# A change to a kernel

A Trainium2 kernel in raw Bass. Each change is traced through the code before it is run; then its result is given, and at the end why.

## The inputs

From the reference program:

~~~python
kernel_name = 'mk_adaln_d1_jaxref_r4_69b49a'
~~~

The reference program's inputs, by name, type and shape:

~~~text
L0_attn_out: float32 [4, 2048, 256]
L0_attn_Ww: float32 [256, 256]
L0_attn_Wr: float32 [256, 256]
L0_attn_decay: float32 [4]
L0_attn_log_alpha: float32 [4]
L0_ffn_w1_w: float32 [1024, 256]
L0_ffn_w1_s: float32 [1024]
L0_ffn_w2_w: float32 [1024, 256]
L0_ffn_w2_s: float32 [1024]
L0_ffn_h1_w: float32 [1024, 1024]
L0_ffn_h1_s: float32 [1024]
L0_ffn_h2_w: float32 [1024, 1024]
L0_ffn_h2_s: float32 [1024]
L0_ffn_w3_w: float32 [256, 1024]
L0_ffn_w3_s: float32 [256]
L0_c: float32 [4, 256]
L0_wmod: float32 [256, 1536]
~~~

## The kernel

This version passes the check below. Parts that the changes do not touch are left out, as marked.

~~~python
from contextlib import ExitStack
import numpy as np
import concourse.bass as bass
from concourse import mybir
F32 = mybir.dt.float32
F32R = mybir.dt.float32r
I32 = mybir.dt.int32
ACT = mybir.ActivationFunctionType
ALU = mybir.AluOpType
AX = mybir.AxisListType
P = 128
B, T, D = 4, 2048, 256
H, DH, C = 4, 64, 64
HID = 1024
KT = D // P
HK = HID // P
NB = 2
NG = B // NB
NP = NB * (H // 2)
STEPS = (T // P) * NG
TOK = NB * P
LEVELS = 6
HB = C // 2
EPS = 1e-5
# ... lines 25 to 28 left out
BLOCKS = BLK_W3 + HK * KT
SLOT = 8
SLOTS = BLOCKS // SLOT
STAGES = 4
EARLY = 2 * STAGES
CO_ID, CO_EYE = 0, P
CO_MASK = CO_EYE + HB
CO_UP = CO_MASK + LEVELS * C
CO_DIST = CO_UP + C
CO_TURN = CO_DIST + 1
CO_ROW = CO_TURN + P
CO_BLK = CO_ROW + P
CO_E = CO_BLK + 2
CO_N = CO_E + 1
# ... lines 43 to 62 left out
def selectors():
    return np.repeat(np.eye(B, dtype=np.float32), P, axis=1)
def half(k):
    return slice(C * k, C * k + C)
def adaln_block(nc, x, wts, wv, wr, wmod, cT, scales, s3, decay, const, sel, out):
    pow_dram = nc.dram_tensor("decay_powers", (H, P), F32, kind="Internal").ap()
    with ExitStack() as ctx:
        def sb(name, shape, dt=F32, c=ctx):
            return c.enter_context(nc.sbuf_tensor(name, [P] + list(shape), dt))
        def sem(name):
            return ctx.enter_context(nc.semaphore(name))
        def sems(name, n):
            return [sem(f"{name}{i}") for i in range(n)]
        duo = [ctx.enter_context(nc.psum_tensor(f"duo{i}", [P, 2, 512], F32)) for i in range(2)]
        solo = [ctx.enter_context(nc.psum_tensor(f"solo{i}", [P, 512], F32)) for i in range(2)]
        mlp = [ctx.enter_context(nc.psum_tensor(f"mlp{i}", [P, 512], F32)) for i in range(2)]
        w_hi = sb("w_hi", [BLOCKS, P], F32R)
        wv_sb = sb("wv_sb", [KT, D])
        wr_sb = sb("wr_sb", [KT, D])
        con = sb("con", [CO_N])
        scale_sb = sb("scale_sb", [4, HK])
        mods = sb("mods", [B, 4, D])
# ... lines 85 to 89 left out
        head_decay = sb("head_decay", [H // 2, 2, C])
        tail_decay = sb("tail_decay", [H])
        chunk_decay = sb("chunk_decay", [H // 2])
        minus_half = sb("minus_half", [NB * H])
        flag_i = sb("flag_i", [1], I32)
        state = [sb(f"state{g}", [NP, DH]) for g in range(NG)]
        rT = [sb(f"rT{g}", [NP, P + 1]) for g in range(NG)]
        xin = sb("xin", [NB, D])
        x_in = sem("x_in")
        decay_in, const_in, c_in, small_in, wst_in = sem("decay_in"), sem("const_in"), sem("c_in"), sem("small_in"), sems("wst_in", STAGES)
        hi_done, diff_done, row_done, gate_done, spread = sem("hi_done"), sem("diff_done"), sem("row_done"), sem("gate_done"), sems("spread", 2)
        exp_ready, gamma_mid, gamma_ready, pow_ready = sem("exp_ready"), sem("gamma_mid"), sem("gamma_ready"), sem("pow_ready")
        pow_turned, pow_row, pow_out, pow_in, pow_full = sem("pow_turned"), sem("pow_row"), sem("pow_out"), sem("pow_in"), sem("pow_full")
        flag_col, flag_row, flag_max, flag_set = sem("flag_col"), sem("flag_row"), sem("flag_max"), sem("flag_set")
        silu_done, mod_full, mod_spread, col_full = sem("silu_done"), sem("mod_full"), sem("mod_spread"), sem("col_full")
        pool_done = sem("pool_done")
        with ExitStack() as tmp:
            wst = [sb(f"wst{s}", [SLOT * P], F32, tmp) for s in range(STAGES)]
            diff = sb("diff", [SLOT * P], F32, tmp)
            wmod_sb = sb("wmod_sb", [KT, 6 * D], F32, tmp)
            cT_sb = sb("cT_sb", [KT, B], F32, tmp)
            scT = sb("scT", [KT, B], F32, tmp)
            s3_sb = sb("s3_sb", [D], F32, tmp)
            sel_sb = sb("sel_sb", [B, P], F32, tmp)
            row = sb("row", [4, D], F32, tmp)
            sgn = sb("sgn", [2, D], F32, tmp)
            mag = sb("mag", [2, D], F32, tmp)
            NPAIR = H // 2
            dec = sb("dec", [NPAIR + H + NPAIR], F32, tmp)
            gam = sb("gam", [NPAIR + H + NPAIR], F32, tmp)
            edec = sb("edec", [NPAIR + H + NPAIR], F32, tmp)
            powers = sb("powers", [H], F32, tmp)
            pow_row_sb = sb("pow_row_sb", [P], F32, tmp)
            hank = sb("hank", [H, C], F32, tmp)
            slot_diff = sb("slot_diff", [SLOTS], F32, tmp)
            any_diff = sb("any_diff", [1], F32, tmp)
            row_diff = sb("row_diff", [1], F32, tmp)
            DEC_PAIR, DEC_ALL, DEC_ALPHA = slice(0, NPAIR), slice(NPAIR, NPAIR + H), slice(NPAIR + H, NPAIR + H + NPAIR)
            with nc.Block() as block:
                @block.sync
                def _(sp):
                    sp.dma_start(dec[:], decay).then_inc(decay_in, 16)
                    sp.dma_start(con[:], const).then_inc(const_in, 16)
                    sp.dma_start(xin[:], x[0:NB, 0:P, :].rearrange("b p d -> p b d")).then_inc(x_in, 16)
                    for s in range(STAGES):
                        sp.dma_start(wst[s][:], wts[s]).then_inc(wst_in[s], 16)
                    def load_slot(u, s):
                        sp.wait_ge(diff_done, u - STAGES + 1)
                        src = wts[u] if isinstance(u, int) else wts[bass.ds(u, 1)].rearrange("a p n -> (a p) n")
                        sp.dma_start(wst[s][:], src).then_inc(wst_in[s], 16)
                    with sp.Fori(1, SLOTS // STAGES) as i:
                        for s in range(STAGES):
                            load_slot(STAGES * i + s, s)
                    for u in range(SLOTS // STAGES * STAGES, SLOTS):
                        load_slot(u, u % STAGES)
                @block.scalar
                def _(act):
                    for dst, src in ((cT_sb[:], cT), (wmod_sb[:], wmod)):
                        act.dma_start(dst, src).then_inc(c_in, 16)
                    for dst, src in ((s3_sb[0:B], s3), (sel_sb[0:B], sel.rearrange("b (a p) -> b a p", p=P)), (scale_sb[:], scales),
                                     (wv_sb[:], wv), (wr_sb[:], wr)):
                        act.dma_start(dst, src).then_inc(small_in, 16)
                    act.wait_ge(c_in, 2 * 16)
                    act.activation(scT[:], cT_sb[:], ACT.Silu).then_inc(silu_done, 1)
                    act.wait_ge(pow_row, 1)
                    act.dma_start(pow_dram, pow_row_sb[0:H, :]).then_inc(pow_out, 16)
                    act.wait_ge(pow_out, 16)
                    for c in range(2):
                        shifted = bass.AP(pow_dram.tensor, pow_dram.offset, [[1, C], [P, H], [1, C]])
                        act.dma_start(hank[half(c)], shifted).then_inc(pow_in, 16)
                    def high(u, s, i):
                        act.wait_ge(wst_in[s], 16 * i + 16)
                        act.copy(w_hi[:, bass.ds(SLOT * u, SLOT), :], wst[s][:].rearrange("p (b n) -> p b n", n=P)).then_inc(hi_done, 1)
                    def rest():
                        for b in range(B):
                            act.wait_ge(mod_spread, b + 1)
                            act.copy(mods[:, b, 0:2, :], duo[b % 2][:, 0, :].rearrange("p (k d) -> p k d", k=2)).then_inc(spread[0], 1)
                    with act.Fori(0, EARLY // STAGES) as i:
                        for s in range(STAGES):
                            high(STAGES * i + s, s, i)
                    rest()
                    with act.Fori(EARLY // STAGES, SLOTS // STAGES) as i:
                        for s in range(STAGES):
                            high(STAGES * i + s, s, i)
                    for u in range(SLOTS // STAGES * STAGES, SLOTS):
                        high(u, u % STAGES, u // STAGES)
                @block.gpsimd
                def _(pool):
                    pool.wait_ge(decay_in, 16)
                    pool.wait_ge(const_in, 16)
                    pool.tensor_scalar(edec[:, 0:NPAIR + H], dec[:, 0:NPAIR + H], -1.0, None, ALU.mult).then_inc(pool_done, 1)
                    pool.tensor_copy(edec[:, DEC_ALPHA], dec[:, DEC_ALPHA]).then_inc(pool_done, 1)
                    pool.memset(chunk_decay[:], float(C)).then_inc(pool_done, 1)
                    pool.wait_ge(pool_done, 3)
                    pool.tensor_tensor(gam[:], con[:, CO_E:CO_E + 1].to_broadcast([P, 2 * NPAIR + H]), edec[:], ALU.pow).then_inc(exp_ready, 1)
                    pool.wait_ge(gamma_ready, 1)
                    pool.tensor_tensor(powers[:], gam[:, DEC_ALL], con[:, CO_DIST:CO_DIST + 1].to_broadcast([P, H]), ALU.pow).then_inc(pow_ready, 1)
                    pool.tensor_tensor(chunk_decay[:], gam[:, DEC_PAIR], chunk_decay[:], ALU.pow)
                    pool.memset(minus_half[:], -0.5)
                    for g in range(NG):
                        pool.memset(state[g][:], 0.0)
                        pool.memset(rT[g][:], 0.0)
                @block.vector
                def _(dve):
                    dve.wait_ge(exp_ready, 1)
                    dve.tensor_scalar(gam[:, 0:NPAIR + H], gam[:, 0:NPAIR + H], 1.0, None, ALU.add).then_inc(gamma_mid, 1)
                    dve.wait_ge(gamma_mid, 1)
                    dve.reciprocal(gam[:, 0:NPAIR + H], gam[:, 0:NPAIR + H]).then_inc(gamma_ready, 1)
                    dve.wait_ge(pow_turned, 1)
                    dve.tensor_copy(pow_row_sb[0:H, :], solo[1][0:H, 0:P]).then_inc(pow_row, 1)
                    def differs(u, s):
                        dve.wait_ge(hi_done, u + 1)
                        if not isinstance(u, int) or u > 0:
                            dve.wait_ge(diff_done, u)
                        dve.scalar_tensor_tensor(diff[:], wst[s][:], 1.0,
                                                 w_hi[:, bass.ds(SLOT * u, SLOT), :].bitcast(F32).rearrange("p b n -> p (b n)"),
                                                 ALU.mult, ALU.not_equal, accum_out=slot_diff[:, bass.ds(u, 1)]).then_inc(diff_done, 1)
                    def tables():
                        dve.wait_ge(pow_full, 2)
                        near_pow = solo[0][:, 0:H * C].rearrange("p (k n) -> p k n", n=C)
                        for k in range(LEVELS):
                            m = con[:, CO_MASK + k * C:CO_MASK + (k + 1) * C]
                            dve.tensor_tensor(level_mask[:, k].rearrange("p e q n -> p (e q) n"), near_pow, m.unsqueeze(1).to_broadcast([P, H, C]), ALU.mult)
                        up = con[:, CO_UP:CO_UP + C].unsqueeze(1).to_broadcast([P, NPAIR, C])
                        for e in range(2):
                            for b in range(NB):
                                dve.tensor_tensor(intra_mask[:, e, b], near_pow[:, e * NPAIR:(e + 1) * NPAIR, :], up, ALU.mult)
                            dve.tensor_copy(tail_decay[:].rearrange("p (q e) -> p e q", e=2)[:, e, :], near_pow[:, e * NPAIR:(e + 1) * NPAIR, C - 1])
                            for c in range(2):
                                row_pow = solo[1][half(e), e * NPAIR * C:(e + 1) * NPAIR * C].rearrange("p (q n) -> p q n", n=C)
                                dve.tensor_copy(head_decay[half(e), :, c, :], row_pow)
                    def modulation():
                        lo_bank, mid_bank, hi_bank = duo[0][0:B, 0, :], duo[0][0:B, 1, :], duo[1][0:B, 0, :]
                        dve.wait_ge(mod_full, 1)
                        dve.tensor_copy(row[0:B, 0, :], lo_bank[:, 0:D])
                        dve.tensor_scalar(row[0:B, 1, :], lo_bank[:, D:2 * D], 1.0, None, ALU.add)
                        dve.tensor_copy(row[0:B, 2, :], mid_bank[:, 0:D])
                        dve.tensor_copy(row[0:B, 3, :], hi_bank[:, D:2 * D]).then_inc(row_done, 1)
                        g = row[0:B, 2:4, :]
                        dve.wait_ge(row_done, 1)
                        dve.tensor_scalar(sgn[0:B], g, 0.0, 2.0, ALU.is_ge, ALU.mult)
                        dve.scalar_tensor_tensor(mag[0:B], g, -1.0, g, ALU.mult, ALU.max).then_inc(gate_done, 1)
                        dve.wait_ge(gate_done, 1)
                        dve.tensor_scalar(sgn[0:B], sgn[0:B], -1.0, None, ALU.add)
                        dve.tensor_scalar(mag[0:B], mag[0:B], 0.25, None, ALU.max).then_inc(gate_done, 1)
                        dve.wait_ge(gate_done, 2)
                        dve.tensor_tensor(g, mag[0:B], sgn[0:B], ALU.mult).then_inc(gate_done, 1)
                        dve.wait_ge(gate_done, 3)
                        dve.wait_ge(small_in, 5 * 16)
                        dve.tensor_tensor(row[0:B, 3, :], row[0:B, 3, :], s3_sb[0:B, :], ALU.mult).then_inc(gate_done, 1)
                        dve.wait_ge(col_full, 1)
                        for k in range(KT):
                            dve.tensor_copy(sbm[:, k, :], mlp[0][:, B * k:B * k + B])
                            dve.tensor_scalar(cb1[:, k, :], mlp[0][:, B * (KT + k):B * (KT + k + 1)], 1.0, None, ALU.add)
                    def rest():
                        for b in range(B):
                            dve.wait_ge(mod_spread, b + 1)
                            dve.tensor_copy(mods[:, b, 2:4, :], duo[b % 2][:, 1, :].rearrange("p (k d) -> p k d", k=2)).then_inc(spread[1], 1)
                        for h in range(NPAIR):
                            dve.tensor_scalar(wr_sb[:, h, :], wr_sb[:, h, :], gam[:, NPAIR + H + h:NPAIR + H + h + 1], None, ALU.mult)
                    modulation()
                    for u in range(STAGES):
                        differs(u, u)
                    tables()
                    with dve.Fori(1, EARLY // STAGES) as i:
                        for s in range(STAGES):
                            differs(STAGES * i + s, s)
                    rest()
                    with dve.Fori(EARLY // STAGES, SLOTS // STAGES) as i:
                        for s in range(STAGES):
                            differs(STAGES * i + s, s)
                    for u in range(SLOTS // STAGES * STAGES, SLOTS):
                        differs(u, u % STAGES)
                    dve.wait_ge(diff_done, SLOTS)
                    dve.tensor_reduce(any_diff[:], slot_diff[:], AX.X, ALU.max).then_inc(flag_col, 1)
                    dve.wait_ge(flag_row, 1)
                    dve.tensor_reduce(row_diff[0:1, :], mlp[1][0:1, 0:P], AX.X, ALU.max).then_inc(flag_max, 1)
                    dve.wait_ge(flag_max, 1)
                    dve.tensor_scalar(flag_i[0:1, :], row_diff[0:1, :], 0.0, None, ALU.is_gt).then_inc(flag_set, 1)
                @block.tensor
                def _(pe):
                    pe.wait_ge(pow_ready, 1)
                    pe.transpose(solo[1][0:H, 0:P], powers[:], con[:, CO_ID:CO_ID + P]).then_inc(pow_turned, 1)
                    pe.wait_ge(silu_done, 1)
                    for i, bank in enumerate((duo[0][0:B, 0, :], duo[0][0:B, 1, :], duo[1][0:B, 0, :])):
                        for k in range(KT):
                            mm = pe.matmul(bank, scT[:, k, :], wmod_sb[:, k, 2 * D * i:2 * D * (i + 1)], start=k == 0, stop=k == KT - 1)
                    mm.then_inc(mod_full, 1)
                    for q in range(2 * KT):
                        for k in range(KT):
                            mm = pe.matmul(mlp[0][:, B * q:B * q + B], wmod_sb[:, k, 3 * D + q * P:3 * D + (q + 1) * P],
                                           scT[:, k, :], start=k == 0, stop=k == KT - 1)
                    mm.then_inc(col_full, 1)
                    pe.wait_ge(pow_in, 32)
                    flat = hank[:].rearrange("p h n -> p (h n)")
                    pe.matmul(solo[0][:, 0:H * C], con[:, CO_TURN:CO_TURN + P], flat, start=True, stop=True).then_inc(pow_full, 1)
                    pe.matmul(solo[1][:, 0:H * C], con[:, CO_ROW:CO_ROW + P], flat, start=True, stop=True).then_inc(pow_full, 1)
                    pe.wait_ge(gate_done, 4)
                    for b in range(B):
                        if b >= 2:
                            for i in range(2):
                                pe.wait_ge(spread[i], b - 1)
                        for i in range(2):
                            mm = pe.matmul(duo[b % 2][:, i, :], sel_sb[0:B, b, :], row[0:B, 2 * i:2 * i + 2, :].rearrange("p k d -> p (k d)"),
                                           start=True, stop=True)
                        mm.then_inc(mod_spread, 1)
                    pe.wait_ge(flag_col, 1)
                    pe.transpose(mlp[1][0:1, 0:P], any_diff[:], con[:, CO_ID:CO_ID + P]).then_inc(flag_row, 1)
        main(nc, ctx, sb, sem, sems, locals())
def main(nc, ctx, sb, sem, sems, env):
    (x, wts, out, duo, solo, mlp, w_hi, wv_sb, wr_sb, con, scale_sb, ca1, sa, ga, gbs, cb1, sbm, level_mask, intra_mask,
     head_decay, tail_decay, chunk_decay, minus_half, flag_i, state, rT, xin, x_in, const_in) = (env[k] for k in (
        "x", "wts", "out", "duo", "solo", "mlp", "w_hi", "wv_sb", "wr_sb", "con", "scale_sb", "ca1", "sa", "ga", "gbs", "cb1", "sbm",
        "level_mask", "intra_mask", "head_decay", "tail_decay", "chunk_decay", "minus_half", "flag_i", "state", "rT",
        "xin", "x_in", "const_in"))
    ident = con[:, CO_ID:CO_ID + P]
    st1 = sb("st1", [NB, 6])
    mv1 = sb("mv1", [NB, 2])
    ve1 = sb("ve1", [NB])
    rstd1 = sb("rstd1", [NB])
    h = sb("h", [NB, D])
# ... lines 311 to 338 left out
    xh = sb("xh", [KT, TOK], F32R)
    xl = sb("xl", [KT, TOK], F32R)
    gate = [sb(f"gate{i}", [TOK]) for i in range(2)]
    full = [sb(f"full{i}", [TOK]) for i in range(2)]
    y = sb("y", [NB, D])
    w_full = sb("w_full", [SLOT, P])
    act_hi = [sb(f"act_hi{i}", [HK, TOK], F32R) for i in range(2)]
    act_lo = [sb(f"act_lo{i}", [HK, TOK], F32R) for i in range(2)]
    ln1_stats, ln1_mv, ln1_ve, ln1_rstd = sem("ln1_stats"), sem("ln1_mv"), sem("ln1_ve"), sem("ln1_rstd")
    h_mid, h_ready, sq_ready, ss_ready = sem("h_mid"), sem("h_ready"), sem("sq_ready"), sem("ss_ready")
    ss_floor, rinv_ready, r_ready, gah_ready, base_ready = (sem(k) for k in (
        "ss_floor", "rinv_ready", "r_ready", "gah_ready", "base_ready"))
    hT_full, hT_ready, rT_full, rT_carry, rT_ready = (sem(k) for k in ("hT_full", "hT_ready", "rT_full", "rT_carry", "rT_ready"))
    v_full, v_ready, kg_full, kg_ready = sem("v_full"), sem("v_ready"), sem("kg_full"), sem("kg_ready")
# ... lines 353 to 368 left out
    layers = [(name, m) for name in ("l1", "l2", "l3") for m in range(HK)]
# ... lines 370 to 377 left out
    def put_after(item, *new):
        at = mixed.index(item) + 1
        mixed[at:at] = new
    put_after(("l1", 1), ("turn", 0))
    put_after(("upd", 1), ("keys", 0))
    put_after(("upd", 2), ("intra", 0))
    for k in range(1, LEVELS - 1):
        put_after(("upd", k), ("turn", k))
    next_norm = {("turn", 2): "stats", ("turn", 3): "norm", ("turn", 4): "unit"}
    def walk(part, now_on, pre=None):
        has_att, has_mlp, has_y, has_next = now_on
        for name, k in mixed:
            if name == "y":
                if has_y:
                    part(name, k)
            elif name in ("l1", "l2", "l3", "ln2"):
                if has_mlp:
                    part(name, k)
            elif has_att:
                part(name, k)
            if has_next and pre and (name, k) in next_norm:
                pre(next_norm[name, k])
    ALL = (True, True, True, True)
    def run(eng, step):
        step(0, 0, 0, (True, False, False, True))
        step(1, 1, 0, (True, True, False, True))
        step(2, 0, 1, ALL)
        with eng.Fori(2, STEPS // 2) as i:
            step(2 * i - 1, 1, i - 1, ALL)
            step(2 * i, 0, i, ALL)
        step(STEPS - 1, 1, STEPS // 2 - 1, (True, True, True, False))
        step(STEPS, 0, STEPS // 2, (False, True, True, False))
        step(STEPS + 1, 1, STEPS // 2, (False, False, True, False))
    def after(eng, semaphore, value):
        if not isinstance(value, int) or value > 0:
            eng.wait_ge(semaphore, value)
    def tokens(dram, g, t):
        rows = slice(t * P, (t + 1) * P) if isinstance(t, int) else bass.ds(t * P, P)
        return dram[g * NB:(g + 1) * NB, rows, :].rearrange("b p d -> p b d")
    def pairs(ap):
        return ap.rearrange("p (q n) -> p q n", q=NP)
    def grams(e):
        return duo[1][:, e, 0:NP * (C + 1)].rearrange("p (q n) -> p q n", n=C + 1)
    def nth(n, k):
        return HK * n - (HK - 1 - k)
    blocks = [(q, c, e) for q in range(NP) for c, e in ((0, 0), (1, 1), (0, 1), (1, 0))]
    tiles = [(q, e, c) for e in range(2) for q in range(NP) for c in range(2)]
    def of_head(ap):
        return ap.rearrange("p (k n) -> p k n", n=HB)
    pair_of = [(b, hp) for b in range(NB) for hp in range(H // 2)]
    UNITS = 3 * HK + 2 * NB
    unit = {key: u for u, key in enumerate(layers)} | {("y", b): 3 * HK + 2 * b for b in range(NB)}
    def units_done(m, u):
        return UNITS * m - (UNITS - 1 - u)
    with nc.Block() as block:
        @block.sync
        def _(sp):
            def load(parts):
                for dst, blk, count in parts:
                    sp.dma_start(w_full[:, dst:dst + count, :],
                                 wts[blk // SLOT].rearrange("p (b n) -> p b n", n=P)[:, blk % SLOT:blk % SLOT + count, :]).then_inc(w_in, 32 // len(parts))
            def load_layers(m):
                for k in range(HK):
                    if k == 0:
                        after(sp, y_full[NB - 1], m - 1)
                    else:
                        sp.wait_ge(l_full[0], nth(m, k - 1))
                    load([(KT * i, w + KT * k, KT) for i, w in enumerate((BLK_W1, BLK_W2))])
                for i, w in ((1, BLK_H1), (2, BLK_H2)):
                    for k in range(HK):
                        if k == 0:
                            sp.wait_ge(l_full[i - 1], nth(m, HK - 1))
                        else:
                            sp.wait_ge(l_full[i], nth(m, k - 1))
                        load([(0, w + HK * k, HK)])
            def load_last(m):
                for k in range(NB):
                    if k == 0:
                        sp.wait_ge(l_full[2], nth(m, HK - 1))
                    else:
                        sp.wait_ge(y_full[k - 1], m)
                    load([(0, BLK_W3, SLOT)])
                    sp.wait_ge(y_half[k], m)
                    load([(0, BLK_W3 + SLOT, SLOT)])
            def program(general):
                run(sp, lambda *args: step(general, *args))
            def step(general, n, g, t, now_on):
                has_att, has_mlp, has_y, has_next = now_on
                if has_next:
                    sp.wait_ge(base_ready, n + 1)
                    sp.dma_start(xin[:], tokens(x, 1 - g, t + g)).then_inc(x_in, 16)
                if has_y:
                    if general:
                        load_last(n - 1)
                    sp.wait_ge(y_ready, n - 1)
                    sp.dma_start(tokens(out, g, t - 1), y[:]).then_inc(y_out, 16)
                if has_mlp and general:
                    load_layers(n)
            any_low = sp.value_load(flag_i[0:1, 0:1], min_val=0, max_val=1)
            with sp.If(any_low > 0):
                program(True)
            with sp.Else():
                program(False)
            sp.wait_ge(y_out, 16 * STEPS)
        @block.gpsimd
        def _(pool):
            def rsqrt(dst, src, done):
                pool.tensor_tensor(dst[:], src[:], minus_half[:, 0:src.shape[1]], ALU.pow).then_inc(done, 1)
            def pre(name, nxt):
                if name == "stats":
                    pool.wait_ge(ln1_ve, nxt)
                    rsqrt(rstd1, ve1, ln1_rstd)
                if name == "norm":
                    pool.wait_ge(ss_floor, nxt)
                    rsqrt(rinv, ssm, rinv_ready)
            def residual(g, nxt, now):
                pool.wait_ge(h_ready, nxt)
                pool.tensor_tensor(gah[:], h[:], ga[:, g * NB:(g + 1) * NB, :], ALU.mult).then_inc(gah_ready, 1)
                pool.wait_ge(gah_ready, nxt)
                if now is not None:
                    pool.wait_ge(x1_ready, now)
                pool.tensor_tensor(base[:], xin[:], gah[:], ALU.add).then_inc(base_ready, 1)
            def step(n, g, t, now_on):
                now, has_next = n + 1, now_on[3]
                def part(name, k):
                    if name == "start":
                        pool.wait_ge(rT_ready, now)
                        pool.tensor_tensor(rg[:].rearrange("p (b q) n -> p b q n", b=NB),
                                           rT[g][:, :, 1:P + 1].rearrange("p (b q) n -> p b q n", b=NB),
                                           head_decay[:].rearrange("p q c n -> p q (c n)").unsqueeze(1).to_broadcast([P, NB, H // 2, P]),
                                           ALU.mult).then_inc(rg_ready, 1)
                    if name == "gram" or (name == "mi" and k < LEVELS - 1):
                        level = k + 1
                        if level == 1:
                            pool.wait_ge(gram_ready, now)
                        if level >= 3:
                            pool.wait_ge(mi_full[level - 2], now)
                        pool.tensor_tensor(lv[level % 2][:].rearrange("p e (b q) n -> p e b (q n)", b=NB),
                                           gram[:].rearrange("p e (b q) n -> p e b (q n)", b=NB),
                                           level_mask[:, level].rearrange("p e q n -> p e (q n)").unsqueeze(2).to_broadcast([P, 2, NB, P]),
                                           ALU.mult).then_inc(lv_ready[level], 1)
                    if name == "attn_out":
                        pool.wait_ge(ln2_ve, now)
                        rsqrt(rstd2, ve2, ln2_rstd)
                        if has_next:
                            residual(1 - g, n + 2, now)
                walk(part, now_on, lambda name: pre(name, n + 2))
            pre("stats", 1)
            pre("norm", 1)
            residual(0, 1, None)
            run(pool, step)
        @block.scalar
        def _(act):
            def step(n, g, t, now_on):
                now = n + 1
                def part(name, k):
                    if name == "start":
                        act.wait_ge(hT_full, now)
                        act.copy(hT[:].rearrange("p k b n -> p (k b n)"), duo[0][:, 0, :]).then_inc(hT_ready, 1)
                    if name == "values":
                        act.wait_ge(v_full, now)
                        act.copy(v[:].rearrange("p b n -> p (b n)"), solo[0][:]).then_inc(v_ready, 1)
                    if name == "gram":
                        act.wait_ge(gram_full, now)
# ... lines 542 to 544 left out
                    if name == "mi":
                        act.wait_ge(mi_full[k], now)
                        act.copy(mi[:].rearrange("p k n -> p (k n)"), duo[0][:, 0, 0:2 * NP * HB]).then_inc(mi_ready[k], 1)
                    if name == "turn":
                        act.wait_ge(inv_t_ready[k], now)
# ... lines 550 to 574 left out
                    if name == "l1":
# ... lines 576 to 580 left out
                        for j in ([k - 1] if k > 0 else []) + ([k] if k == HK - 1 else []):
                            act.wait_ge(prod_ready, nth(n, j))
                            act.copy(act_hi[0][:, j, :], full[j % 2][:]).then_inc(l1_hi, 1)
                    if name in ("l2", "l3"):
                        layer = 1 if name == "l2" else 2
                        act.wait_ge(l_full[layer], nth(n, k))
                        if k >= 2:
                            act.wait_ge(l_ready[layer], nth(n, k - 2))
                        else:
                            act.wait_ge(l_ready[layer - 1], nth(n, HK - 2 + k))
                        s = scale_sb[:, layer + 1, k:k + 1]
                        act.activation(full[k % 2][:], mlp[k % 2][:, 0:TOK], ACT.Gelu, scale=s)
                        act.activation(act_hi[layer % 2][:, k, :], mlp[k % 2][:, 0:TOK], ACT.Gelu, scale=s).then_inc(l_act[layer], 1)
                walk(part, now_on)
            run(act, step)
        @block.vector
        def _(dve):
            def norm_stats(src, st, mv, ve, count, stats_done, mv_done, ve_done):
                for b in range(NB):
                    ins = dve.bn_stats(st[:, b, :], src[:, b, :])
                ins.then_inc(stats_done, 1)
                dve.wait_ge(const_in, 16)
                dve.wait_ge(stats_done, count)
                for b in range(NB):
                    ins = dve.bn_aggr(mv[:, b, :], st[:, b, :])
                ins.then_inc(mv_done, 1)
                dve.wait_ge(mv_done, count)
                dve.tensor_scalar(ve[:], mv[:, :, 1], EPS, None, ALU.add).then_inc(ve_done, 1)
            def pre(name, g, nxt):
                if name == "stats":
                    dve.wait_ge(x_in, 16 * nxt)
                    norm_stats(xin, st1, mv1, ve1, nxt, ln1_stats, ln1_mv, ln1_ve)
                if name == "norm":
                    dve.wait_ge(ln1_rstd, nxt)
                    after(dve, base_ready, nxt - 1)
                    for b in range(NB):
                        ins = dve.scalar_tensor_tensor(h[:, b, :], xin[:, b, :], mv1[:, b, 0:1], ca1[:, g * NB + b, :], ALU.subtract, ALU.mult)
                    ins.then_inc(h_mid, 1)
                    dve.wait_ge(h_mid, nxt)
                    for b in range(NB):
                        ins = dve.scalar_tensor_tensor(h[:, b, :], h[:, b, :], rstd1[:, b:b + 1], sa[:, g * NB + b, :], ALU.mult, ALU.add)
                    ins.then_inc(h_ready, 1)
                    dve.wait_ge(h_ready, nxt)
                    dve.tensor_tensor(r[:], h[:], h[:], ALU.mult).then_inc(sq_ready, 1)
                    dve.wait_ge(sq_ready, nxt)
                    dve.tensor_reduce(ss[:], r[:].rearrange("p b (h d) -> p (b h) d", h=H), AX.X, ALU.add).then_inc(ss_ready, 1)
                    dve.wait_ge(ss_ready, nxt)
                    dve.tensor_scalar(ssm[:], ss[:], 1e-24, None, ALU.max).then_inc(ss_floor, 1)
                if name == "unit":
                    dve.wait_ge(rinv_ready, nxt)
                    dve.tensor_tensor(r[:].rearrange("p b (h d) -> p (b h) d", h=H), h[:].rearrange("p b (h d) -> p (b h) d", h=H),
                                      rinv[:].unsqueeze(2).to_broadcast([P, NB * H, DH]), ALU.mult).then_inc(r_ready, 1)
            def step(n, g, t, now_on):
                now = n + 1
                def low_part(layer, k):
                    dve.tensor_tensor(act_lo[layer % 2][:, k, :], full[k % 2][:], act_hi[layer % 2][:, k, :].bitcast(F32),
                                      ALU.subtract).then_inc(l_ready[layer], 1)
                def part(name, k):
# ... lines 639 to 706 left out
                    if name == "l1":
# ... lines 708 to 710 left out
                        up, s = mlp[k % 2][:, TOK:2 * TOK], scale_sb[:, 1, k:k + 1]
                        dve.scalar_tensor_tensor(full[k % 2][:], up, s, gate[k % 2][:], ALU.mult, ALU.mult).then_inc(prod_ready, 1)
                        for j in ([k - 1] if k > 0 else []) + ([k] if k == HK - 1 else []):
                            dve.wait_ge(l1_hi, nth(n, j))
# ... lines 715 to 719 left out
                    if name == "y":
                        m = n - 1
                        dve.wait_ge(y_full[k], m)
                        if k == 0:
                            after(dve, y_out, 16 * (m - 1))
                        dve.tensor_tensor(y[:, k, :], mlp[k][:, 0:D], gbs[:, g * NB + k, :], ALU.mult).then_inc(y_mid[k], 1)
                        dve.wait_ge(y_mid[k], m)
                        ins = dve.tensor_tensor(y[:, k, :], y[:, k, :], x1[g][:, k, :], ALU.add)
                        if k == NB - 1:
                            ins.then_inc(y_ready, 1)
                walk(part, now_on, lambda name: pre(name, 1 - g, n + 2))
            for name in ("stats", "norm", "unit"):
                pre(name, 0, 1)
            run(dve, step)
        @block.tensor
        def _(pe):
            def program(general):
                run(pe, lambda *args: step(general, *args))
            def step(general, n, g, t, now_on):
                now = n + 1
                def weights_in(m, u):
                    pe.wait_ge(w_in, 32 * units_done(m, u))
                def product(dst, w, parts, is_first, is_last):
                    for i, part in enumerate(parts):
                        general_ops = (w[1], part.bitcast(F32)) if general else (w[0], part)
                        mm = pe.matmul(dst, *general_ops, start=is_first and i == 0, stop=is_last and i == 1)
                    return mm
# ... lines 747 to 901 left out
                        pe.wait_ge(xn2_ready, n)
                        for kt in range(KT):
                            for b in range(NB):
                                mm = pe.transpose(solo[1][:, (kt * NB + b) * P:(kt * NB + b + 1) * P], xn2[:, b, kt * P:(kt + 1) * P], ident)
                        mm.then_inc(h2T_full, 1)
                walk(part, now_on)
            any_low = pe.value_load(flag_i[0:1, 0:1], min_val=0, max_val=1)
            with pe.If(any_low > 0):
                program(True)
            with pe.Else():
                program(False)
INPUTS = ("x", "wts", "wv", "wr", "wmod", "cT", "scales", "s3", "decay", "const", "sel")
def kernel(**inputs):
# ... lines 915 to 917 left out
    def turned(w):
        o, i = w.shape
        return w.reshape(o // P, P, i // P, P).transpose(3, 0, 2, 1).reshape(P, -1, P)
# ... lines 921 to 940 left out
    aps = [nc.dram_tensor(f"in_{k}", arrays[k].shape, F32, kind="ExternalInput").ap() for k in INPUTS]
    out = nc.dram_tensor("out_y", (B, T, D), F32, kind="ExternalOutput").ap()
# ... lines 943 to 946 left out
~~~

## The check

Each version is built for the chip and then run in the instruction-level simulator with its race detector on. The run must end, and the outputs must be finite and agree with the reference within bounds. A version can fail by a data race, a semaphore race, a deadlock, NaN or inf, wrong values, a read of memory that it has not written, or a refusal by the build. The simulator fills memory that was never written with NaN and refuses most reads of bytes that still belong to an earlier tile.

## Change 1, to the kernel above

~~~diff
--- before.py
+++ after.py
@@ -95,6 +95,14 @@
         state = [sb(f"state{g}", [NP, DH]) for g in range(NG)]
         rT = [sb(f"rT{g}", [NP, P + 1]) for g in range(NG)]
         xin = sb("xin", [NB, D])
+        with ExitStack() as early:
+            wst = [sb(f"wst{s}", [SLOT * P], F32, early) for s in range(STAGES)]
+            diff = sb("diff", [SLOT * P], F32, early)
+        act_hi = [sb(f"act_hi{i}", [HK, TOK], F32R) for i in range(2)]
+        act_lo = [sb(f"act_lo{i}", [HK, TOK], F32R) for i in range(2)]
+        slot_diff = sb("slot_diff", [SLOTS])
+        any_diff = sb("any_diff", [1])
+        row_diff = sb("row_diff", [1])
         x_in = sem("x_in")
         decay_in, const_in, c_in, small_in, wst_in = sem("decay_in"), sem("const_in"), sem("c_in"), sem("small_in"), sems("wst_in", STAGES)
         hi_done, diff_done, row_done, gate_done, spread = sem("hi_done"), sem("diff_done"), sem("row_done"), sem("gate_done"), sems("spread", 2)
@@ -103,9 +111,21 @@
         flag_col, flag_row, flag_max, flag_set = sem("flag_col"), sem("flag_row"), sem("flag_max"), sem("flag_set")
         silu_done, mod_full, mod_spread, col_full = sem("silu_done"), sem("mod_full"), sem("mod_spread"), sem("col_full")
         pool_done = sem("pool_done")
+        def load_slot(sp, u):
+            if u >= STAGES:
+                sp.wait_ge(diff_done, u - STAGES + 1)
+            sp.dma_start(wst[u % STAGES][:], wts[u]).then_inc(wst_in[u % STAGES], 16)
+        def high_part(act, u):
+            act.wait_ge(wst_in[u % STAGES], 16 * (u // STAGES + 1))
+            act.copy(w_hi[:, SLOT * u:SLOT * (u + 1), :], wst[u % STAGES][:].rearrange("p (b n) -> p b n", n=P)).then_inc(hi_done, 1)
+        def differs(dve, u):
+            dve.wait_ge(hi_done, u + 1)
+            if u > 0:
+                dve.wait_ge(diff_done, u)
+            dve.scalar_tensor_tensor(diff[:], wst[u % STAGES][:], 1.0,
+                                     w_hi[:, SLOT * u:SLOT * (u + 1), :].bitcast(F32).rearrange("p b n -> p (b n)"),
+                                     ALU.mult, ALU.not_equal, accum_out=slot_diff[:, u:u + 1]).then_inc(diff_done, 1)
         with ExitStack() as tmp:
-            wst = [sb(f"wst{s}", [SLOT * P], F32, tmp) for s in range(STAGES)]
-            diff = sb("diff", [SLOT * P], F32, tmp)
             wmod_sb = sb("wmod_sb", [KT, 6 * D], F32, tmp)
             cT_sb = sb("cT_sb", [KT, B], F32, tmp)
             scT = sb("scT", [KT, B], F32, tmp)
@@ -121,9 +141,6 @@
             powers = sb("powers", [H], F32, tmp)
             pow_row_sb = sb("pow_row_sb", [P], F32, tmp)
             hank = sb("hank", [H, C], F32, tmp)
-            slot_diff = sb("slot_diff", [SLOTS], F32, tmp)
-            any_diff = sb("any_diff", [1], F32, tmp)
-            row_diff = sb("row_diff", [1], F32, tmp)
             DEC_PAIR, DEC_ALL, DEC_ALPHA = slice(0, NPAIR), slice(NPAIR, NPAIR + H), slice(NPAIR + H, NPAIR + H + NPAIR)
             with nc.Block() as block:
                 @block.sync
@@ -131,17 +148,18 @@
                     sp.dma_start(dec[:], decay).then_inc(decay_in, 16)
                     sp.dma_start(con[:], const).then_inc(const_in, 16)
                     sp.dma_start(xin[:], x[0:NB, 0:P, :].rearrange("b p d -> p b d")).then_inc(x_in, 16)
-                    for s in range(STAGES):
+                    sp.dma_start(wst[0][:], wts[0]).then_inc(wst_in[0], 16)
+                    sp.wait_ge(pow_row, 1)
+                    sp.dma_start(pow_dram, pow_row_sb[0:H, :]).then_inc(pow_out, 16)
+                    sp.dma_start(wst[1][:], wts[1]).then_inc(wst_in[1], 16)
+                    sp.wait_ge(pow_out, 16)
+                    for c in range(2):
+                        shifted = bass.AP(pow_dram.tensor, pow_dram.offset, [[1, C], [P, H], [1, C]])
+                        sp.dma_start(hank[half(c)], shifted).then_inc(pow_in, 16)
+                    for s in range(2, STAGES):
                         sp.dma_start(wst[s][:], wts[s]).then_inc(wst_in[s], 16)
-                    def load_slot(u, s):
-                        sp.wait_ge(diff_done, u - STAGES + 1)
-                        src = wts[u] if isinstance(u, int) else wts[bass.ds(u, 1)].rearrange("a p n -> (a p) n")
-                        sp.dma_start(wst[s][:], src).then_inc(wst_in[s], 16)
-                    with sp.Fori(1, SLOTS // STAGES) as i:
-                        for s in range(STAGES):
-                            load_slot(STAGES * i + s, s)
-                    for u in range(SLOTS // STAGES * STAGES, SLOTS):
-                        load_slot(u, u % STAGES)
+                    for u in range(STAGES, EARLY + STAGES):
+                        load_slot(sp, u)
                 @block.scalar
                 def _(act):
                     for dst, src in ((cT_sb[:], cT), (wmod_sb[:], wmod)):
@@ -151,28 +169,12 @@
                         act.dma_start(dst, src).then_inc(small_in, 16)
                     act.wait_ge(c_in, 2 * 16)
                     act.activation(scT[:], cT_sb[:], ACT.Silu).then_inc(silu_done, 1)
-                    act.wait_ge(pow_row, 1)
-                    act.dma_start(pow_dram, pow_row_sb[0:H, :]).then_inc(pow_out, 16)
-                    act.wait_ge(pow_out, 16)
-                    for c in range(2):
-                        shifted = bass.AP(pow_dram.tensor, pow_dram.offset, [[1, C], [P, H], [1, C]])
-                        act.dma_start(hank[half(c)], shifted).then_inc(pow_in, 16)
-                    def high(u, s, i):
-                        act.wait_ge(wst_in[s], 16 * i + 16)
-                        act.copy(w_hi[:, bass.ds(SLOT * u, SLOT), :], wst[s][:].rearrange("p (b n) -> p b n", n=P)).then_inc(hi_done, 1)
-                    def rest():
-                        for b in range(B):
-                            act.wait_ge(mod_spread, b + 1)
-                            act.copy(mods[:, b, 0:2, :], duo[b % 2][:, 0, :].rearrange("p (k d) -> p k d", k=2)).then_inc(spread[0], 1)
-                    with act.Fori(0, EARLY // STAGES) as i:
-                        for s in range(STAGES):
-                            high(STAGES * i + s, s, i)
-                    rest()
-                    with act.Fori(EARLY // STAGES, SLOTS // STAGES) as i:
-                        for s in range(STAGES):
-                            high(STAGES * i + s, s, i)
-                    for u in range(SLOTS // STAGES * STAGES, SLOTS):
-                        high(u, u % STAGES, u // STAGES)
+                    for u in range(EARLY // 2):
+                        high_part(act, u)
+                    for b in range(B):
+                        act.wait_ge(mod_spread, b + 1)
+                        act.copy(mods[:, b, 0:2, :], duo[b % 2][:, 0, :].rearrange("p (k d) -> p k d", k=2)).then_inc(spread[0], 1)
+                        high_part(act, EARLY // 2 + b)
                 @block.gpsimd
                 def _(pool):
                     pool.wait_ge(decay_in, 16)
@@ -197,13 +199,6 @@
                     dve.reciprocal(gam[:, 0:NPAIR + H], gam[:, 0:NPAIR + H]).then_inc(gamma_ready, 1)
                     dve.wait_ge(pow_turned, 1)
                     dve.tensor_copy(pow_row_sb[0:H, :], solo[1][0:H, 0:P]).then_inc(pow_row, 1)
-                    def differs(u, s):
-                        dve.wait_ge(hi_done, u + 1)
-                        if not isinstance(u, int) or u > 0:
-                            dve.wait_ge(diff_done, u)
-                        dve.scalar_tensor_tensor(diff[:], wst[s][:], 1.0,
-                                                 w_hi[:, bass.ds(SLOT * u, SLOT), :].bitcast(F32).rearrange("p b n -> p (b n)"),
-                                                 ALU.mult, ALU.not_equal, accum_out=slot_diff[:, bass.ds(u, 1)]).then_inc(diff_done, 1)
                     def tables():
                         dve.wait_ge(pow_full, 2)
                         near_pow = solo[0][:, 0:H * C].rearrange("p (k n) -> p k n", n=C)
@@ -241,31 +236,18 @@
                         for k in range(KT):
                             dve.tensor_copy(sbm[:, k, :], mlp[0][:, B * k:B * k + B])
                             dve.tensor_scalar(cb1[:, k, :], mlp[0][:, B * (KT + k):B * (KT + k + 1)], 1.0, None, ALU.add)
-                    def rest():
-                        for b in range(B):
-                            dve.wait_ge(mod_spread, b + 1)
-                            dve.tensor_copy(mods[:, b, 2:4, :], duo[b % 2][:, 1, :].rearrange("p (k d) -> p k d", k=2)).then_inc(spread[1], 1)
-                        for h in range(NPAIR):
-                            dve.tensor_scalar(wr_sb[:, h, :], wr_sb[:, h, :], gam[:, NPAIR + H + h:NPAIR + H + h + 1], None, ALU.mult)
+                    for u in range(2):
+                        differs(dve, u)
                     modulation()
-                    for u in range(STAGES):
-                        differs(u, u)
+                    for u in range(2, EARLY // 2):
+                        differs(dve, u)
                     tables()
-                    with dve.Fori(1, EARLY // STAGES) as i:
-                        for s in range(STAGES):
-                            differs(STAGES * i + s, s)
-                    rest()
-                    with dve.Fori(EARLY // STAGES, SLOTS // STAGES) as i:
-                        for s in range(STAGES):
-                            differs(STAGES * i + s, s)
-                    for u in range(SLOTS // STAGES * STAGES, SLOTS):
-                        differs(u, u % STAGES)
-                    dve.wait_ge(diff_done, SLOTS)
-                    dve.tensor_reduce(any_diff[:], slot_diff[:], AX.X, ALU.max).then_inc(flag_col, 1)
-                    dve.wait_ge(flag_row, 1)
-                    dve.tensor_reduce(row_diff[0:1, :], mlp[1][0:1, 0:P], AX.X, ALU.max).then_inc(flag_max, 1)
-                    dve.wait_ge(flag_max, 1)
-                    dve.tensor_scalar(flag_i[0:1, :], row_diff[0:1, :], 0.0, None, ALU.is_gt).then_inc(flag_set, 1)
+                    for b in range(B):
+                        dve.wait_ge(mod_spread, b + 1)
+                        dve.tensor_copy(mods[:, b, 2:4, :], duo[b % 2][:, 1, :].rearrange("p (k d) -> p k d", k=2)).then_inc(spread[1], 1)
+                        differs(dve, EARLY // 2 + b)
+                    for h in range(NPAIR):
+                        dve.tensor_scalar(wr_sb[:, h, :], wr_sb[:, h, :], gam[:, NPAIR + H + h:NPAIR + H + h + 1], None, ALU.mult)
                 @block.tensor
                 def _(pe):
                     pe.wait_ge(pow_ready, 1)
@@ -293,15 +275,15 @@
                             mm = pe.matmul(duo[b % 2][:, i, :], sel_sb[0:B, b, :], row[0:B, 2 * i:2 * i + 2, :].rearrange("p k d -> p (k d)"),
                                            start=True, stop=True)
                         mm.then_inc(mod_spread, 1)
-                    pe.wait_ge(flag_col, 1)
-                    pe.transpose(mlp[1][0:1, 0:P], any_diff[:], con[:, CO_ID:CO_ID + P]).then_inc(flag_row, 1)
         main(nc, ctx, sb, sem, sems, locals())
 def main(nc, ctx, sb, sem, sems, env):
     (x, wts, out, duo, solo, mlp, w_hi, wv_sb, wr_sb, con, scale_sb, ca1, sa, ga, gbs, cb1, sbm, level_mask, intra_mask,
-     head_decay, tail_decay, chunk_decay, minus_half, flag_i, state, rT, xin, x_in, const_in) = (env[k] for k in (
+     head_decay, tail_decay, chunk_decay, minus_half, flag_i, state, rT, xin, act_hi, act_lo, slot_diff, any_diff, row_diff) = (env[k] for k in (
         "x", "wts", "out", "duo", "solo", "mlp", "w_hi", "wv_sb", "wr_sb", "con", "scale_sb", "ca1", "sa", "ga", "gbs", "cb1", "sbm",
         "level_mask", "intra_mask", "head_decay", "tail_decay", "chunk_decay", "minus_half", "flag_i", "state", "rT",
-        "xin", "x_in", "const_in"))
+        "xin", "act_hi", "act_lo", "slot_diff", "any_diff", "row_diff"))
+    x_in, const_in, diff_done, flag_col, flag_row, flag_max, flag_set, load_slot, high_part, differs = (env[k] for k in (
+        "x_in", "const_in", "diff_done", "flag_col", "flag_row", "flag_max", "flag_set", "load_slot", "high_part", "differs"))
     ident = con[:, CO_ID:CO_ID + P]
     st1 = sb("st1", [NB, 6])
     mv1 = sb("mv1", [NB, 2])
@@ -342,8 +324,6 @@
     full = [sb(f"full{i}", [TOK]) for i in range(2)]
     y = sb("y", [NB, D])
     w_full = sb("w_full", [SLOT, P])
-    act_hi = [sb(f"act_hi{i}", [HK, TOK], F32R) for i in range(2)]
-    act_lo = [sb(f"act_lo{i}", [HK, TOK], F32R) for i in range(2)]
     ln1_stats, ln1_mv, ln1_ve, ln1_rstd = sem("ln1_stats"), sem("ln1_mv"), sem("ln1_ve"), sem("ln1_rstd")
     h_mid, h_ready, sq_ready, ss_ready = sem("h_mid"), sem("h_ready"), sem("sq_ready"), sem("ss_ready")
     ss_floor, rinv_ready, r_ready, gah_ready, base_ready = (sem(k) for k in (
@@ -384,22 +364,26 @@
     for k in range(1, LEVELS - 1):
         put_after(("upd", k), ("turn", k))
     next_norm = {("turn", 2): "stats", ("turn", 3): "norm", ("turn", 4): "unit"}
-    def walk(part, now_on, pre=None):
+    def walk(part, now_on, pre=None, split=None):
         has_att, has_mlp, has_y, has_next = now_on
         for name, k in mixed:
             if name == "y":
                 if has_y:
                     part(name, k)
             elif name in ("l1", "l2", "l3", "ln2"):
+                slot = EARLY + layers.index((name, k)) if name != "ln2" else SLOTS
                 if has_mlp:
                     part(name, k)
+                elif split and slot < SLOTS:
+                    split(slot)
             elif has_att:
                 part(name, k)
             if has_next and pre and (name, k) in next_norm:
                 pre(next_norm[name, k])
     ALL = (True, True, True, True)
+    def first_step(step):
+        step(0, 0, 0, (True, False, False, True))
     def run(eng, step):
-        step(0, 0, 0, (True, False, False, True))
         step(1, 1, 0, (True, True, False, True))
         step(2, 0, 1, ALL)
         with eng.Fori(2, STEPS // 2) as i:
@@ -473,6 +457,11 @@
                     sp.dma_start(tokens(out, g, t - 1), y[:]).then_inc(y_out, 16)
                 if has_mlp and general:
                     load_layers(n)
+            sp.wait_ge(base_ready, 1)
+            sp.dma_start(xin[:], tokens(x, 1, 0)).then_inc(x_in, 16)
+            for u in range(EARLY + STAGES, SLOTS):
+                load_slot(sp, u)
+            sp.wait_ge(flag_set, 1)
             any_low = sp.value_load(flag_i[0:1, 0:1], min_val=0, max_val=1)
             with sp.If(any_low > 0):
                 program(True)
@@ -525,6 +514,7 @@
             pre("stats", 1)
             pre("norm", 1)
             residual(0, 1, None)
+            first_step(step)
             run(pool, step)
         @block.scalar
         def _(act):
@@ -591,7 +581,8 @@
                         s = scale_sb[:, layer + 1, k:k + 1]
                         act.activation(full[k % 2][:], mlp[k % 2][:, 0:TOK], ACT.Gelu, scale=s)
                         act.activation(act_hi[layer % 2][:, k, :], mlp[k % 2][:, 0:TOK], ACT.Gelu, scale=s).then_inc(l_act[layer], 1)
-                walk(part, now_on)
+                walk(part, now_on, split=lambda slot: high_part(act, slot))
+            first_step(step)
             run(act, step)
         @block.vector
         def _(dve):
@@ -727,9 +718,16 @@
                         ins = dve.tensor_tensor(y[:, k, :], y[:, k, :], x1[g][:, k, :], ALU.add)
                         if k == NB - 1:
                             ins.then_inc(y_ready, 1)
-                walk(part, now_on, lambda name: pre(name, 1 - g, n + 2))
+                walk(part, now_on, lambda name: pre(name, 1 - g, n + 2), lambda slot: differs(dve, slot))
             for name in ("stats", "norm", "unit"):
                 pre(name, 0, 1)
+            first_step(step)
+            dve.wait_ge(diff_done, SLOTS)
+            dve.tensor_reduce(any_diff[:], slot_diff[:], AX.X, ALU.max).then_inc(flag_col, 1)
+            dve.wait_ge(flag_row, 1)
+            dve.tensor_reduce(row_diff[0:1, :], mlp[1][0:1, 0:P], AX.X, ALU.max).then_inc(flag_max, 1)
+            dve.wait_ge(flag_max, 1)
+            dve.tensor_scalar(flag_i[0:1, :], row_diff[0:1, :], 0.0, None, ALU.is_gt).then_inc(flag_set, 1)
             run(dve, step)
         @block.tensor
         def _(pe):
@@ -905,6 +903,10 @@
                                 mm = pe.transpose(solo[1][:, (kt * NB + b) * P:(kt * NB + b + 1) * P], xn2[:, b, kt * P:(kt + 1) * P], ident)
                         mm.then_inc(h2T_full, 1)
                 walk(part, now_on)
+            first_step(lambda *args: step(False, *args))
+            pe.wait_ge(flag_col, 1)
+            pe.transpose(mlp[1][0:1, 0:P], any_diff[:], ident).then_inc(flag_row, 1)
+            pe.wait_ge(flag_set, 1)
             any_low = pe.value_load(flag_i[0:1, 0:1], min_val=0, max_val=1)
             with pe.If(any_low > 0):
                 program(True)
~~~

### Trace

1. Hunks in order.
   - Allocation: `wst` and `diff` move into an `early` stack that closes at once. `act_hi`, `act_lo`, `slot_diff`, `any_diff` and `row_diff` are then allocated in `ctx`.
   - Helpers: `load_slot`, `high_part` and `differs` move to function level, with plain integer slots.
   - `tmp`: loses `wst`, `diff`, `slot_diff`, `any_diff` and `row_diff`.
   - sync, block 1: takes over the `pow_dram` store and `hank` loads, then loads slots up to `EARLY + STAGES - 1`.
   - scalar, block 1: copies slots 0 to 7, interleaved with the `mods` copies.
   - vector, block 1: compares slots 0 to 7; the flag code leaves.
   - tensor, block 1: the flag transpose leaves.
   - `main`: new env names; `walk` gains `split`; `run` loses step 0, now `first_step`.
   - Block 2: sync loads the remaining slots and waits `flag_set`; vector and tensor compute the flag after step 0; tensor waits `flag_set` before `value_load`.

2. What shares bytes? One `wst` is 8·128·4 = 4096 B, four are 16 KiB, `diff` is 4 KiB. `act_hi[i]` is 8·256·4 = 8 KiB, so two are 16 KiB, and `act_lo` is another 16 KiB. With sequential reuse after `early` closes, `act_hi[0]` lies on `wst[0..1]`, `act_hi[1]` on `wst[2..3]`, and the first half of `act_lo[0]` on `diff`. `slot_diff` starts beyond. The aliasing is real, so its order has to be shown.

3. When is `act_hi` first written? Step 0 has `has_mlp` False, so the first write is step 1's `act.copy(act_hi[0][:, j, :], ...)` after `act.wait_ge(prod_ready, nth(n, j))`. The vector engine increments `prod_ready` only after its tail `dve.wait_ge(diff_done, SLOTS)`. Each `differs(u)` waits `hi_done`, whose copy waits `wst_in`. So every DMA write, copy read and compare read of `wst` finishes first. `act_hi[1]` is later still. `act_lo[0]` is written by the vector engine itself after the same `diff_done` wait, which covers the last write of `diff`. The aliasing is ordered by waits, not by queue position.

4. Slot counts. With W1, W2 and W3 at HK·KT = 16 blocks each and H1, H2 at 64, BLOCKS is 176 and SLOTS is 22 (the `BLK_` lines are left out, but the load loops imply these sizes). `walk` gives slot 8 + index: l1 gives 8 to 15, l2 k = 0..5 gives 16 to 21, l2 k = 6 gives 22, which `slot < SLOTS` rejects. Slots 0 to 7 are done in block 1: scalar does 0..3 then 4..7; vector does 0, 1, then 2, 3, then 4..7. All 22 columns of `slot_diff` are written before the reduce.

5. Does block 1 end? Sync's last load is u = 11, waiting `diff_done` ≥ 8; eight compares happen there. u = 4 waits 1, u = 7 waits 4, and `differs(3)` precedes `tables()`. Slots 8 to 11 may still be in flight at the block's end; scalar waits `wst_in[0] >= 48` for slot 8 in block 2.

6. Could the moved `pow` chain lock up? Sync sends `dec`, `con`, `xin` and `wst[0]`, then waits `pow_row`. That needs vector after `pow_turned`, tensor after `pow_ready`, and pool after `decay_in` and `const_in`, all already issued. `differs(0)` and `differs(1)` come after `pow_row` on the vector queue, and `wst[1]` is issued after the store. `modulation` needs `mod_full`, `small_in` and `col_full`; none needs sync's later loads. `differs(2)` needs `wst[2]`, issued after `pow_out`, which only the store feeds. `tables` needs `pow_in`, issued before `wst[2]`. No cycle. The DRAM store and reload stay ordered by `sp.wait_ge(pow_out, 16)`, which the Trainium skill asks of a DMA that reads what another wrote.

7. The spread loop: scalar at b copies bank 0 of `duo[b % 2]`, increments `spread[0]`, then does `high_part(4 + b)`; vector mirrors it on bank 1. Tensor at b = 2 waits both `spread` ≥ 1, before rewriting `duo[0]`. Each increment precedes the new slot work of its own b, and slot 4, ahead of the increments at b = 1, needs only `diff_done` ≥ 1 for its load, so nothing is withheld. `wr_sb` scaling still follows `small_in` from `modulation`.

8. Block 2, sync: `base_ready` ≥ 1, then `tokens(x, 1, 0)`; this equals the old step 0, `tokens(x, 1 - g, t + g)` with g = t = 0. Loads 12 to 21 wait `diff_done` 9 to 18. The next `xin` load (step 1) comes after `flag_set`; vector's step 0 needs only `x_in` ≥ 32, already supplied. No circle there.

9. Step 0 interleaving: scalar at slot u needs the load, which needs `differs(u - 4)`, run in block 1 for slots 8 to 11 and found four layer items earlier in the same `mixed` list for the rest; vector at slot u needs scalar's copy at the same item. That matches the existing direction, where scalar's l1 at k waits `prod_ready` for k − 1. Part of the `mixed` construction is left out; its l1, l2 order must ascend for the layers to work at all.

10. Semaphore counts: a second load into one `wst` slot is issued only after `diff_done` shows the former compare, itself after scalar's wait. No wait can be met by the wrong DMA.

11. Flag: vector finishes step 0, reduces, increments `flag_col`; tensor finishes step 0, waits, transposes into `mlp[1]`, increments `flag_row`; vector reduces, writes `flag_i`, increments `flag_set`. Sync and tensor both wait `flag_set` before `value_load`. Tensor's step 1 write to `mlp[1]` follows `flag_set`, so vector's PSUM read is over. Attention use of `mlp` in step 0 would sit in omitted lines.

12. `w_hi` slots 8 to 21 are now written in block 2. Tensor reads them from step 1, after `flag_set`, which follows every `hi_done`. Step 0 passes `general` False, which matters only to the layers and `y`, and step 0 runs neither; its attention parts are left out.

13. Names: the env tuple and key lists match, and `wst`, `diff` live in closures. Space: block 1 gains about 12 KiB (32 added, 20 freed); `w_hi` 88 KiB, `mods` 16 KiB, `tmp` about 25 KiB and the rest stay well below 208 KiB. Block 2 grows by about 100 B; its total cannot be formed.

14. Weighing: no fault is found. The riskiest access is `act_hi` written over `wst`, closed by `prod_ready` following `dve.wait_ge(diff_done, SLOTS)`. Residual doubt lies in handles used after their stack closed and in omitted attention lines. The forecast is that it passes.

Verdict before the run: it passes the check (chance of passing: 82 in 100).

### Result

The version read memory that it had not written, or went out of bounds.

~~~text
RuntimeError: Attempt to read data for sbuf tensor wst0 (id: 26) accessed memory that's potentially conflicting with
  - act_hi0 (line 71, 
~~~

## Trying a fix

The cut message names `wst0`, the tensor being read, and `act_hi0`, the one in conflict; id 26 belongs to `wst0`, and the line number 71 follows `act_hi0`. The change's `early` stack closes at once, so the allocator hands the 4096 B of `wst[0]` to the 8 KiB of `act_hi[0]`. The helpers still use the closed handle, and the read is refused whatever waits order it. The other `wst` buffers and `diff` have the same slip. A repair needs storage that stays open. Twenty more KiB would risk the space limit, so idle live tensors serve: `w_full` is one slot, `gate` plus `full` are 4·256·4 = 4096 B, and `act_lo[0]` takes `diff`. Two F32 slots remain, so `STAGES` becomes 2 and `EARLY` stays 8. No DMA then writes F32 into an F32R matmul operand.

~~~diff
--- before.py
+++ after.py
@@ -30,6 +30,6 @@
 SLOT = 8
 SLOTS = BLOCKS // SLOT
-STAGES = 4
-EARLY = 2 * STAGES
+STAGES = 2
+EARLY = 4 * STAGES
 CO_ID, CO_EYE = 0, P
 CO_MASK = CO_EYE + HB
@@ -96,9 +96,12 @@
         rT = [sb(f"rT{g}", [NP, P + 1]) for g in range(NG)]
         xin = sb("xin", [NB, D])
-        with ExitStack() as early:
-            wst = [sb(f"wst{s}", [SLOT * P], F32, early) for s in range(STAGES)]
-            diff = sb("diff", [SLOT * P], F32, early)
         act_hi = [sb(f"act_hi{i}", [HK, TOK], F32R) for i in range(2)]
         act_lo = [sb(f"act_lo{i}", [HK, TOK], F32R) for i in range(2)]
+        w_full = sb("w_full", [SLOT, P])
+        late = sb("late", [4 * TOK])
+        gate = [late[:, i * TOK:(i + 1) * TOK] for i in range(2)]
+        full = [late[:, (2 + i) * TOK:(3 + i) * TOK] for i in range(2)]
+        wst = [w_full[:].rearrange("p b n -> p (b n)"), late[:]]
+        diff = act_lo[0][:, 0:SLOT * P // TOK, :].rearrange("p k n -> p (k n)")
         slot_diff = sb("slot_diff", [SLOTS])
         any_diff = sb("any_diff", [1])
@@ -321,8 +324,6 @@
     xh = sb("xh", [KT, TOK], F32R)
     xl = sb("xl", [KT, TOK], F32R)
-    gate = [sb(f"gate{i}", [TOK]) for i in range(2)]
-    full = [sb(f"full{i}", [TOK]) for i in range(2)]
+    gate, full, w_full = (env[k] for k in ("gate", "full", "w_full"))
     y = sb("y", [NB, D])
-    w_full = sb("w_full", [SLOT, P])
     ln1_stats, ln1_mv, ln1_ve, ln1_rstd = sem("ln1_stats"), sem("ln1_mv"), sem("ln1_ve"), sem("ln1_rstd")
     h_mid, h_ready, sq_ready, ss_ready = sem("h_mid"), sem("h_ready"), sem("sq_ready"), sem("ss_ready")
~~~

Every staging byte now belongs to an open tensor. `w_full`, `gate` and `full` serve the MLP only from step 1, behind `flag_set` or `diff_done`. With two slots, load u waits for compare u - 2, which stands earlier in the shared order, so no circle appears. Block 2 needs no more space than the version that already built. Risks are `[:]` on a view, an F32R output of the compare, and left-out uses of `gate`; a pass is likely. Chance of passing: 77 in 100.

The patched version failed with a data race.

~~~text
RaceCondition: Single-core race (core 0)
READ(late) without proper synchronization with prior op WRITE(late) which is Activation instruction #2463, but this READ is only synchronized with Activation instructions through #2462.
Prior Instruction I-1950 : ACT Activation wait:S[l_ready2]>=253 out=[dt.float32@late_set+512:[[1024, 128], [1, 256]]] in=[dt.float32@mlp0_set:[[512, 128], [1, 256]], 0, dt.float32@scale_sb_set+30:[[32, 128], [1, 1]], 0] func=ActivationFunctionType.Gelu 
Current Instruction I-1959 : ACT TensorCopy wait:S[wst_in1]>=80 out=[dt.float32r@w_hi_set+9216:[[22528, 128], [1, 1024]]] in=[dt.float32@late_set:[[1024, 128], [1, 1024]]]  update:S[hi_done]++1
~~~

### A second try, on top of the first

The staging fault is gone: the run reached the last step, where another fault of the change shows. In the message the reader I-1959 copies `late` into `w_hi` at 9216 = 9·1024, slot 9, waiting for `wst_in1` at 80 = 16·(9 // 2 + 1). The prior I-1950 is an l3 Gelu into `full[0]` at 512; its 253 is `nth(32, 4)`, hence step 32, k = 6. Slot 9 thus runs again after step 32. The reason is `walk`: its `split` branch asks only that `has_mlp` is False, true of step 0 and also of `step(STEPS + 1, ...)`. Old counts satisfy its waits there, so scalar recopies used buffers and vector recompares. `split` must fire in step 0 alone; `has_att` is True there and False in the last step, and one guard in `walk` serves both engines.

~~~diff
--- before.py
+++ after.py
@@ -376,5 +376,5 @@
                 if has_mlp:
                     part(name, k)
-                elif split and slot < SLOTS:
+                elif has_att and split and slot < SLOTS:
                     split(slot)
             elif has_att:
~~~

With `has_att` False in step 33, neither `high_part` nor `differs` is emitted there, so the late read of `late` vanishes. Step 0 keeps all fourteen slots, 8 to 21, and its waits and counts stay as run. Space does not change. Everything before step 33 ran past the race detector; what remains is the last `y` work and the comparison of values, so a pass is likely. Chance of passing: 92 in 100.

The patched version passed the check.

The run confirms that the replay is gone and the outputs agree; the patched version was not run on a chip. The guard cures the fault. The first patch stays, adds more order than needed and gives up two of four slots. "The staging fault is gone" and "another fault" are false: the same replay reads slot 8 first. So "refused whatever waits order it" and "A repair needs storage that stays open" are unproven. "Everything before step 33 ran past the race detector" is not shown for every engine; vector, for one, may still have been behind scalar.

## Why change 1 failed

One fault explains both failures, and it is the replay of `split` in the last step; the closing of `early` need not be a fault. Slot 8 is the first slot replayed, and it lies in the first `wst` buffer. In step 0 the bytes had not yet been written as `act_hi`; by the last step they had, and the checker refuses a read of bytes that now belong to another tensor. The first patch removed the refusal by giving the views open storage, so the replay went on to a read with no order after the Gelu write.

The rule that decides the race is that, on a semaphore that only rises, a wait for a count that the same engine has already waited for orders nothing new; the refused read is decided by whose bytes they are by then. The earlier kernel had no `split`: its compares all ran in the first block.

A chip could be harmed by the failing version (not run): the replay puts activations into `w_hi`, the `BLK_W3` blocks included, and no wait orders these copies after the `y` products. The lines of the `y` products are left out, so this is not traced in full.

The trace in hindsight. Step 4 went wrong: "`walk` gives slot 8 + index" was run for step 0 only. The tuples in `run` are printed, and walking `split` through every one would have shown the replay.

Step 3 fell with it. "every DMA write, copy read and compare read of `wst` finishes first" holds for the first pass only, and so does "covers the last write of `diff`", since the replayed compares write `diff` again. Step 10's "No wait can be met by the wrong DMA" is false too: in the last step the replay's wait for `wst_in` is met by loads of the first pass, and its wait for `hi_done` by copies of the first pass. Step 12's account of `w_hi`, with every write before `flag_set`, misses the rewrite at the end.

Step 2 had found the right overlay, and step 14 named it as the riskiest access, but closed it with a wait that orders only the first pass. Step 14's doubt about handles used after their stack closed came near the message without finding the late call.

To carry over. When work is hung on the False side of a flag in a shared step walker, run every flag tuple through that branch, the drain steps included. Where buffers are overlaid, check that no later call reads or writes the old name behind a counter wait that is already met.
